# A change to a kernel

A Trainium2 kernel in raw Bass. Each change is traced through the code before it is run; then its result is given, and at the end why.

## The inputs

From the reference program:

~~~python
kernel_name = 'mk_vit_tower_cls_d1_tok_img1024_r4_669928'
~~~

The reference program's inputs, by name, type and shape:

~~~text
x: float32 [32, 256, 256, 1]
cls_tok: float32 [1, 1, 256]
L0_tok_Wa: float32 [1024, 1]
L0_tok_ba: float32 [1]
L0_tok_Wd1: float32 [3072, 3]
L0_tok_bd1: float32 [3]
L0_tok_Wd2: float32 [12288, 3]
L0_tok_bd2: float32 [3]
L0_tok_Wd3: float32 [49152, 3]
L0_tok_bd3: float32 [3]
L0_attn_R: float32 [256, 256]
L0_ffn_gate_w: float32 [8, 256]
L0_ffn_ln_gamma: float32 [256]
L0_ffn_ln_beta: float32 [256]
L0_ffn_fc1s: float32 [8, 1024, 256]
L0_ffn_b1s: float32 [8, 1024]
L0_ffn_fc2s: float32 [8, 256, 1024]
L0_ffn_b2s: float32 [8, 256]
~~~

## The kernel

This version passes the check below. Parts that the changes do not touch are left out, as marked.

~~~python
from contextlib import ExitStack
import concourse.bass as bass
from concourse import mybir
ALU = mybir.AluOpType
ACT = mybir.ActivationFunctionType
AX_X = mybir.AxisListType.X
F32 = mybir.dt.float32
F32R = mybir.dt.float32r
BF16 = mybir.dt.bfloat16
F16 = mybir.dt.float16
I32 = mybir.dt.int32
P = 128
NB = 32
# ... lines 14 to 16 left out
NT = 257
NE = 8
NF = 1024
KTOK = NB * NT // NE
NJ = 10
CG = 8
DG = D + NE
LEAF = 4
SLOTS = [P] * 8 + [KTOK - 8 * P]
CHUNKS = [(0, 3), (3, 6), (6, 9)]
TAIL_W = sum(SLOTS[6:])
# ... lines 28 to 40 stand in the diff
def build_program(nc, x, cls_tok, Wa, ba, Wd1, bd1, Wd2, bd2, Wd3, bd3, R, gate_w, gate_wT, gamma, beta,
                  fc1T, b1, fc2T, b2, b2T, const, out, debug=None):
    ctx = ExitStack()
    with ctx:
        def sb(name, shape, dt=F32):
            return ctx.enter_context(nc.sbuf_tensor(name, shape, dt))
        def sem(name):
            return ctx.enter_context(nc.semaphore(name))
        rows = nc.dram_tensor("rows", [NB * NT, DG], F32).ap()
        out_rows = out.rearrange("b t d -> (b t) d")
        bank = [ctx.enter_context(nc.psum_tensor(f"bank{i}", [P, 512], F32)) for i in range(8)]
        Zb, Hb, Tb, Rb, Sb, Pb, Ab0, Ab1 = bank
# ... lines 53 to 55 left out
        Lb = [bank[0], bank[1], bank[6]]
        RB = [{1: [bank[3 * h + k][:, 0:384] for k in range(3)], 3: [bank[3 * h + k][:, 384:480] for k in range(3)],
               2: [bank[6][:, 0:192], bank[6][:, 192:384], bank[7][:, 0:192]]} for h in range(NH)]
        RA = [bank[3 * h][:, 480:512] for h in range(NH)]
        C = sb("C", [P, NCONST])
        def cst(name):
            return C[:, CONST[name][0]:CONST[name][1]]
        ident = cst("ident")
# ... lines 64 to 74 left out
        sd0 = sb("sd0", [P, NB, NH])
        dm = sb("dm", [P, NB, NH])
        GV = sb("GV", [P, NH, 2, 4, NB])
        V = sb("V", [P, 2, NT])
        ge = sb("ge", [P, 2, NT])
# ... lines 80 to 92 stand in the diff
        need = sb("need", [P, 2])
        tot = sb("tot", [P, 2])
        beg = sb("beg", [P, 2])
        fin = sb("fin", [P, 2])
        begM = sb("begM", [P, 5, 2])
        finM = sb("finM", [P, 5, 2])
        TB = sb("TB", [P, 2, NT + 3], BF16)
        iot = sb("iot", [P, KTOK])
        ohu = sb("ohu", [P, KTOK], BF16)
        oh = sb("oh", [P, KTOK], BF16)
# ... lines 103 to 105 left out
        jk = sb("jk", [P, NT], BF16)
# ... lines 107 to 109 left out
        b2b = [sb(f"b2b{i}", [P, D]) for i in range(2)]
        ot = [sb(f"ot{i}", [P, D]) for i in range(2)]
        bn0 = sb("bn0", [P, NH, 6])
        bn1 = sb("bn1", [P, NH, 6])
        sg = sb("sg", [P, NE])
# ... lines 115 to 121 stand in the diff
        BIG = sb("BIG", [P, NB * NH * D])
        XS = BIG[:, :].rearrange("p (h g b c) -> p h g b c", h=NH, b=NB, c=CG)
        ARENA = sb("ARENA", [P, 10816])
        a = [0]
        def cut(n):
# ... lines 127 to 152 left out
        ET = [sb(f"ET{i}", [P, 2, NT]) for i in range(2)]
        GT = [sb(f"GT{i}", [P, 2, NE + NT]) for i in range(2)]
# ... lines 155 to 157 left out
        ST = [sb(f"ST{i}", [P, 16]) for i in range(2)]
# ... lines 159 to 184 left out
        WH = [[ctx.enter_context(nc.sbuf_tensor(f"w{l}{'hl'[i]}{eh}", [P, k, n], F32R)) for i in range(2)]
              for l, k, n in ((1, 2, NF), (2, 8, D)) for eh in range(2)]
        w1s, w2s = WH[0:2], WH[2:4]
        hT = [[ctx.enter_context(nc.sbuf_tensor(f"h{'hl'[i]}{p}", [P, 8, 384], F32R)) for i in range(2)]
              for p in range(2)]
        raw = ctx.enter_context(nc.sbuf_tensor("raw", [P, 2 * NF], F32))
        yT = [[ctx.enter_context(nc.sbuf_tensor(f"y{'hl'[i]}{p}", [P, 2, 384], F32R)) for i in range(2)]
              for p in range(2)]
        oT = ctx.enter_context(nc.sbuf_tensor("oT", [P, 2, TAIL_W], F32))
        ob = [ctx.enter_context(nc.sbuf_tensor(f"ob{i}", [P, D], F32)) for i in range(3)]
        yg = [ctx.enter_context(nc.sbuf_tensor(f"yg{i}", [P, 9, DG], F32)) for i in range(2)]
        names = """ld_const ld_x0 ld_x1 ld_x2 ld_x3 ld_par ld_band0 ld_band1 ld_band2 ld_band3 ld_bias ld_cls cvt wp wp_part wp_v rep lg_mm lg_m lg_r z_mm z_c z_e bw_t bw_c w8_mm w8 wide
# ... lines 197 to 203 stand in the diff
            if not isinstance(count, int) or count > 0:
                eng.wait_ge(s[name], count)
        def apart(eng):
            eng.nop(nofuse=True)
        LAG = 4
        UNROLL = 4
        W0, W1 = NE + 129, NE + NT
# ... lines 211 to 238 left out
        def place_bank(job, t):
            return bank[6 + t % 2] if isinstance(job.q, int) and job.q == 0 else bank[7]
        SLICES = range(NF // P)
# ... lines 242 to 246 left out
        def flat(weights, half):
            return weights[:, :, :].rearrange("p a b -> p (a b)")[:, half * NF:(half + 1) * NF]
# ... lines 249 to 279 left out
        def _(sp):
# ... lines 281 to 311 left out
            def emit(_t, _nxt, _a, _b, _c, _d, m):
                if m:
                    dst = out_img[bass.ds(m.n, 1), D:].rearrange("b (h p d) -> p (b h) d", h=NH, p=P)
                    sp.wait_ge(s["base"], m.n + 1)
# ... lines 316 to 320 left out
            def weights(el, eh, layer):
                q, e = el * 2 + eh, el + 4 * eh
                for half in range(2):
                    part = slice(half * NF, (half + 1) * NF)
                    after(sp, f"wlo{half}", q * 2 + layer)
                    sp.dma_start(raw[:, part], (fc1T, fc2T)[layer][bass.ds(e, 1), :, part].rearrange("e p c -> p (e c)"))\
                        .then_inc(s[f"wld{half}"], 16)
# ... lines 328 to 334 left out
            sp.wait_ge(s["gt_v"], 2)
            for h in range(NH):
                sp.dma_start(vt[:, :, h, :], GL[:, :, h, :]).then_inc(s["vt_st"], 16)
# ... lines 338 to 347 left out
        def _(po):
# ... lines 349 to 352 left out
            po.wait_ge(s["cls_d"], 1)
            po.wait_ge(s["zero"], 1)
            g.tensor_tensor(cst8[:, 3:4], cst8[:, 2:3], mhalf[:, 0:1], ALU.pow).then_inc(s["cls_p"], 1)
            def columns(m):
# ... lines 357 to 363 left out
                po.wait_ge(s["xc_l"], m.n + 1)
                g.tensor_tensor(dst[:, :, 0:64], L1[:, :, 0::2], L1[:, :, 1::2], ALU.add)
                g.tensor_tensor(dst[:, :, 64:128], L1[:, :, 0::2], L1[:, :, 1::2], ALU.subtract).then_inc(s["xc"], 1)
            def emit(t, nxt, _a, b, _c, d, m):
                st = ST[t.p]
                if d:
                    po.wait_ge(s["eg_ev"], d.n + 1)
                    apart(po)
                    g.tensor_copy(TEG[:, bass.ds(d.n, 1), :, :].rearrange("p b h e -> p (b h) e"), Ex[d.r][:, :, D:DG])\
                        .then_inc(s["teg"], 1)
                if m:
                    po.wait_ge(s["u"], m.n + 1)
                    apart(po)
                    g.tensor_copy(TUG[:, bass.ds(m.n, 1), :, :].rearrange("p b h e -> p (b h) e"), U[m.p][:, :, D:DG])\
                        .then_inc(s["tug"], 1)
                if b:
                    after(po, "hcE", b.n - 1)
                    po.wait_ge(s["st0"], b.n + 1)
                if m:
                    po.wait_ge(s["st1"], m.n + 1)
                apart(po)
                g.tensor_scalar(A6[:, 0:4], st[:, 1:8:2], EPS, None, ALU.add)
                g.tensor_scalar(nm[t.p][:, :], st[:, 0:8:2], -1.0, None, ALU.mult)
                g.tensor_scalar(A6[:, 4:6], st[:, 5:8:2], 1.0 + EPS, EPS * EPS, ALU.mult, ALU.add)\
                    .then_inc(s["var"], 1)
                po.wait_ge(s["var"], t.n + 1)
                g.tensor_tensor(st[:, 8:14], A6[:, :], mhalf[:, :], ALU.pow).then_inc(s["pow"], 1)
                po.wait_ge(s["pow"], t.n + 1)
                apart(po)
                g.tensor_tensor(N6[t.p][:, 0:4], st[:, 8:12], nm[t.p][:, :], ALU.mult)
                g.tensor_tensor(N6[t.p][:, 4:6], st[:, 12:14], nm[t.p][:, 2:4], ALU.mult)
# ... lines 395 to 398 left out
                if isinstance(t.n, int) and t.n == 0:
                    po.wait_ge(s["cls_d"], 2)
                    g.tensor_tensor(cpw[:, 2:4], cpw[:, 0:2], mhalf[:, 0:2], ALU.pow).then_inc(s["cls_p"], 1)
                if isinstance(t.n, int) and t.n == 2:
                    for q in range(2, 4):
                        po.wait_ge(s[f"ld_x{q}"], 16)
            for q in range(2):
                po.wait_ge(s[f"ld_x{q}"], 16)
            columns(Step(0, 0))
            po.wait_ge(s["st_set"], 2)
            steps(po, emit)
            def low(eh, q, layer, half):
                hi, lo = (w1s, w2s)[layer][eh]
# ... lines 412 to 419 stand in the diff
                eh, m = job.eh, SLOTS[t]
                po.wait_ge(s["ixd"], job.q * 9 + t + 1)
                apart(po)
                g.indirect_dma_start(out=yg[eh][0:m, t, :], out_offset=None, in_=rows,
                                     in_offset=tok(ap=idx[eh][0:m, t:t + 1], axis=0))\
                    .then_inc(s[f"gat{eh}{t // 3}"], 16)
            def keep_index(job):
                eh = job.eh
                if not isinstance(job.q, int) or job.q > 1:
                    for r in range(3):
                        po.wait_ge(s[f"scat{r}"], (job.q - 1) * 48)
                apart(po)
                g.tensor_copy(sidx[eh][:, 0:8], idx[eh][:, 0:8])
                g.tensor_copy(sidx[eh][0:SLOTS[8], 8:9], idx[eh][0:SLOTS[8], 8:9]).then_inc(s["idc"], 1)
            def scatter(job, t):
                m = SLOTS[t]
                po.wait_ge(s["omul"], job.q * 9 + t + 1)
                if t == 0:
                    po.wait_ge(s["idc"], job.q + 1)
                    for r in range(3):
                        after(po, f"scat{r}", job.q * 48)
                apart(po)
# ... lines 442 to 444 left out
            po.wait_ge(s["cls_st"], 48)
            for q in range(2):
                po.wait_ge(s[f"base_st{q}"], 16 * NB // 2)
                po.wait_ge(s[f"yp_st{q}"], 16 * NB // 2)
            po.wait_ge(s["vt_st"], 32)
# ... lines 450 to 472 left out
        def _(act):
# ... lines 474 to 478 left out
            A = nc.scalar
# ... lines 480 to 485 left out
            def mix_exp(i):
                act.wait_ge(s["z_c"], 3 * i + 3)
                A.activation(z2[:, i, 1:NJ], z2[:, i, 1:NJ], ACT.Exp)
                A.activation(z2[:, i, 0:1], zz[:, i, 0:1], ACT.Exp, scale=-1.0).then_inc(s["z_e"], 1)
# ... lines 490 to 495 left out
            def base_rows(m, h):
                if h == 0:
                    after(act, f"base_st{m.p}", m.h * 16)
                half = A.activation(Bs[m.p][:, h, :], H1[m.p][:, h, :], ACT.Identity,
                                    bias=N6[m.p][:, 2 + h:3 + h], scale=O1[m.p][:, h:h + 1])
                if h == 1:
                    half.then_inc(s["base"], 1)
            def emit(t, _nxt, _a, b, c, d, m):
                if isinstance(t.n, int) and t.n == EARLY + 7:
                    act.wait_ge(s["gt_c"], 6)
                    A.activation(GM[:, 0:EARLY, :, :], GL[:, 0:EARLY, :, :], ACT.Tanh).then_inc(s["gt_t"], 1)
                if isinstance(t.n, int) and t.n == 2:
                    act.wait_ge(s["cls_d"], 3)
                    A.activation(cgl[:, :], cgl[:, :], ACT.Tanh).then_inc(s["cls_a"], 1)
# ... lines 510 to 517 left out
                if d:
# ... lines 519 to 522 left out
                    A.activation(Pr[d.p][:, 0:129], Sb[:, KEYS[0][0]:KEYS[0][1]], ACT.Exp, bias=nmx[d.p][:, 0:1],
                                 accum_out=rsm[d.p][:, 0:1])
                    A.activation(Pr[d.p][:, 129:386], Sb[:, KEYS[1][0]:KEYS[1][1]], ACT.Exp, bias=nmx[d.p][:, 1:2],
                                 accum_out=rsm[d.p][:, 1:2]).then_inc(s["pexp"], 1)
# ... lines 527 to 529 left out
                if d:
                    after(act, "av", d.n - 1)
                    act.wait_ge(s["pt"], d.n + 1)
                    A.activation(PTS[d.p][:, :], Pb[:, 0:384], ACT.Copy).then_inc(s["pt_ev"], 1)
                if old:
                    base_rows(old, 1)
                if c:
                    act.wait_ge(s["er"], c.n + 1)
                    A.activation(GT[c.p][:, :, NE + 1:], Rb[:, :].rearrange("p (c t) -> p c t", c=2), ACT.Copy)\
                        .then_inc(s["er_ev"], 1)
                if b:
                    after(act, "av", b.n - 3)
                    act.wait_ge(s["nrm"], t.n + 1)
                    for h in range(NH):
                        last = A.activation(Ex[b.r][:, h, 0:D], hc[b.r][:, h, :], ACT.Identity,
                                            bias=N6[t.p][:, h:h + 1], scale=ST[t.p][:, 8 + h:9 + h])
                    last.then_inc(s["hcE"], 1)
                if m:
                    after(act, f"yp_st{m.p}", m.h * 16)
                    act.wait_ge(s["nrm"], t.n + 1)
                    for h in range(NH):
                        last = A.activation(Yp[m.p][:, h, :], H1[m.p][:, h, :], ACT.Identity,
                                            bias=N6[t.p][:, 4 + h:5 + h], scale=ST[t.p][:, 12 + h:13 + h])
                    last.then_inc(s["yp"], 1)
                if isinstance(t.n, int) and t.n == 4:
                    mix_table(1)
            steps(act, emit)
            for h in range(NH):
# ... lines 558 to 564 stand in the diff
                A.activation(flat(hi, half), raw[:, half * NF:(half + 1) * NF], ACT.Copy).then_inc(s["whi"], 1)
            def high_rows(job):
                act.wait_ge(s["yr"], job.j + 1)
                after(act, "hmm", (job.j - 1) * 8)
                for d in range(2):
                    last = A.activation(yT[job.p][0][:, d, 0:job.w], bank[2 + d][:, 0:job.w], ACT.Copy)
                last.then_inc(s["yhi"], 1)
# ... lines 572 to 577 stand in the diff
                act.wait_ge(s["hmm"], n)
                apart(act)
                A.activation(h[:, 0:cur.w], h[:, 0:cur.w], ACT.Gelu_apprx_tanh,
                             bias=b1s[:, bass.ds(cur.e, 1), f]).then_inc(s["hact"], 1)
                act.wait_ge(s["hact"], n)
                A.activation(hT[cur.p][0][:, f, 0:cur.w], h[:, 0:cur.w], ACT.Copy).then_inc(s["hhi"], 1)
            def weighed(prev, t):
# ... lines 585 to 593 left out
                A.activation(ob[t % 3][0:m, :], src, ACT.Copy,
                             scale=yg[prev.eh][0:m, t, bass.ds(prev.e + D, 1)]).then_inc(s["omul"], 1)
            def emit(prev, cur, nxt, _tiles):
                for f in SLICES:
                    if cur:
                        hidden(cur, f)
                    if cur and cur.q_next and cur.c != 1 and f in WHIGH_AT:
                        high(1 - cur.eh, cur.q + 1, cur.c // 2, WHIGH_AT.index(f))
                    if nxt and f == HIGH_AT:
                        high_rows(nxt)
                    if prev and prev.c < 2 and f in OB_AT:
                        weighed(prev, prev.t0 + OB_AT.index(f))
# ... lines 606 to 615 stand in the diff
        @block.tensor
        def _(pe):
            T = nc.tensor
            pe.wait_ge(s["ld_const"], 16)
            def repeat(lv, h, out_, k):
                r = D >> lv + 1
                if lv == 3:
                    w, src = cst("rep3")[0:32, h * P:(h + 1) * P], slice(0, 32)
                else:
                    w, src = cst(f"rep{lv}")[h * r:(h + 1) * r, :], slice(h * r, (h + 1) * r)
                return T.matmul(out_, w, (bandA[src, :] if k is None else band[lv][src, k, :]), start=True, stop=True)
# ... lines 627 to 643 left out
            def logits(i, n0, n1):
                for n in range(n0, n1):
# ... lines 646 to 649 left out
                    last = T.matmul(LG[i], WP[:, h, c * CG:(c + 1) * CG, :].rearrange("p c j -> p (c j)"),
# ... lines 651 to 691 left out
            def emit(t, _nxt, a, _b, c, d, _m):
# ... lines 693 to 703 left out
                if a:
                    after(pe, "q", a.n)
                    pe.wait_ge(s["wide"], a.n + 1)
                    pe.wait_ge(s["xc"], a.n + 1)
# ... lines 708 to 722 left out
                if d:
# ... lines 724 to 726 left out
                    for q, c0 in enumerate((1, 130, 258)):
                        last = T.transpose(Pb[:, q * P:(q + 1) * P], Pr[d.p][:, c0:c0 + P], ident)
# ... lines 729 to 734 left out
                if d:
                    after(pe, "u", d.n)
                    pe.wait_ge(s["pt_ev"], d.n + 1)
                    T.matmul(Ab[0][:, 0:DG], PTS[d.p][:, 0:P], Ex[d.r][:, 0, :], start=True, stop=True)
                    T.matmul(Ab[1][:, 0:DG], PTS[d.p][:, P:2 * P], Ex[d.r][:, 0, :], start=True, stop=False)
                    T.matmul(Ab[1][:, 0:DG], PTS[d.p][:, 2 * P:3 * P], Ex[d.r][:, 1, :], start=False, stop=True)\
                        .then_inc(s["av"], 1)
                if c:
                    after(pe, "pexp", c.n)
                    pe.wait_ge(s["er_ev"], c.n + 1)
                    for h, (c0, w) in enumerate(((0, W0), (W0, W1))):
                        for j in range(2):
                            T.matmul(Sb[:, c0:c0 + w], ET[c.p][:, j, 1 + h * P:1 + (h + 1) * P], GT[c.p][:, j, 0:w],
                                     start=(j == 0), stop=False)
                        last = T.matmul(Sb[:, c0 + w - P:c0 + w], identb[:, :], causalb[:, :], start=False, stop=True)
# ... lines 750 to 752 left out
            steps(pe, emit)
            pe.wait_ge(s["vsp_t"], 2)
            for h in range(NH):
                for eh in range(2):
                    q = 2 * h + eh
# ... lines 758 to 772 stand in the diff
            pe.wait_ge(s["tk_c"], 2)
            T.matmul(bank[4][:, 0:2], cst("before"), tot[:, :], start=True, stop=True).then_inc(s["tk_mm"], 1)
            def place(job, t):
                n, m = job.q * 9 + t, SLOTS[t]
                split = isinstance(job.q, int) and job.q == 0
                if t == 0:
                    pe.wait_ge(s["oh_first" if split else "ohd"], job.q + 1)
# ... lines 780 to 782 left out
                T.matmul(place_bank(job, t)[0:m, 0:NT + 3], oh[:, t * P:t * P + m], TB[:, job.eh, :], start=True,
                         stop=True).then_inc(s["smm"], 1)
            def turn(job):
                after(pe, "yt", job.j)
                pe.wait_ge(s[f"gat{job.eh}{job.c}"], 48 * (job.el + 1))
                for d in range(2):
                    for t in range(job.t0, job.t1):
                        m, at = SLOTS[t], (t - job.t0) * P
                        last = T.transpose(bank[2 + d][:, at:at + m], yg[job.eh][0:m, t, d * P:(d + 1) * P],
                                           ident[0:m, 0:m])
                last.then_inc(s["yt_t"], 1)
            def first(cur, f):
# ... lines 795 to 797 left out
                for n, (d, i, k) in enumerate((d, i, k) for d in range(2) for i, k in PARTS):
                    last = T.matmul(Lb[ring(cur, f)][:, 0:cur.w], w1s[cur.eh][i][:, d, f * P:(f + 1) * P],
                                    yT[cur.p][k][:, d, 0:cur.w], start=(n == 0), stop=(n == 5))
                last.then_inc(s["hmm"], 1)
            def token_term(prev, u, n):
# ... lines 803 to 810 left out
                mm = T.matmul(bank[4 + t % 2][:, 0:D], hT[prev.p][i][:, f, at:at + P], w2s[prev.eh][k][:, f, :],
# ... lines 812 to 814 left out
            def tail_term(prev, d, n):
# ... lines 816 to 820 left out
                mm = T.matmul(bank[4 + d][:, 0:TAIL_W], w2s[prev.eh][i][:, f, d * P:(d + 1) * P],
# ... lines 822 to 824 left out
            def tail_back(prev):
                pe.wait_ge(s["oev"], prev.q * 2 + 2)
                for d in range(2):
                    for t in range(prev.t0, prev.t1):
                        m, at = SLOTS[t], (t - prev.t0) * P
                        last = T.transpose(back_bank(t)[0:m, d * P:(d + 1) * P], oT[:, d, at:at + m], ident)
                last.then_inc(s["obk"], 1)
            def emit(prev, cur, nxt, tiles):
                if cur:
                    if cur.c == 0:
                        for half in range(2):
                            pe.wait_ge(s[f"wlo{half}"], cur.q * 2 + 1)
                    pe.wait_ge(s["yt"], cur.j + 1)
                for f in SLICES:
                    if cur:
                        first(cur, f)
                    if prev:
                        if prev.c == 0 and f == 0:
                            for half in range(2):
                                pe.wait_ge(s[f"wlo{half}"], prev.q * 2 + 2)
# ... lines 845 to 856 left out
                    turn(Job(0, 0))
            jobs(pe, emit)
        @block.vector
        def _(dve):
            v = nc.vector
# ... lines 862 to 868 stand in the diff
                B, sign = RB[h][lv], cst("sign")[:, lv - 1:lv]
                bs = bsum[h][lv]
                v.scalar_tensor_tensor(out=bs, in0=B[2], scalar=sign, in1=bs, op0=ALU.mult, op1=ALU.add)\
                    .then_inc(s["wp_part"], 1)
                parts[0] += 1
# ... lines 874 to 876 left out
                for q, op in ((0, ALU.add), (1, ALU.subtract)):
                    for u in range(1 << (lv - 1)):
                        last = v.scalar_tensor_tensor(out=dst[:, :, q, u, :], in0=B[0].rearrange("p (x j) -> p x j", j=3),
                                                      scalar=sign, in1=bs.rearrange("p (x j) -> p x j", j=3),
                                                      op0=ALU.mult, op1=op)
                return last
            for h in range(NH):
# ... lines 884 to 886 left out
                v.tensor_copy(WP[:, h, :, 0:1].rearrange("p (x u) j -> p x (u j)", u=8),
                              RA[h].unsqueeze(2).to_broadcast([P, 32, 8]))
# ... lines 889 to 893 left out
            def link(ins):
                k[0] += 1
                ins.then_inc(s["cls_t2"], 1)
                dve.wait_ge(s["cls_t2"], k[0])
            s["cls_t2"] = sem("cls_chain")
            link(v.bn_stats(cbn[:, :], clsb[:, :]))
            link(v.bn_aggr(cst8[:, 0:2], cbn[:, :]))
# ... lines 901 to 903 left out
            link(v.tensor_scalar(CX[:, 0:D], clsb[:, :], cst8[:, 0:1], cst8[:, 3:4], ALU.subtract, ALU.mult))
            for e in range(NE):
                last = v.tensor_tensor_reduce(out=junk[:, :], in0=CX[:, 0:D], in1=gwb[:, e, :], scale=1.0, scalar=0.0,
                                              op0=ALU.mult, op1=ALU.add, accum_out=CX[:, D + e:D + e + 1])
                last = link(last)
            link(v.tensor_tensor(ch[:, 0:D], clsb[:, :], CX[:, 0:D], ALU.add))
            v.tensor_copy(junk[:, 0:1], CX[:, 0:1]).then_inc(s["cls_t"], 1)
            def cls_logits(e0, e1):
                for e in range(e0, e1):
                    link(v.tensor_tensor_reduce(out=junk[:, :], in0=ch[:, 0:D], in1=gwb[:, e, :], scale=1.0, scalar=0.0,
                                                op0=ALU.mult, op1=ALU.add, accum_out=ch[:, D + e:D + e + 1]))
            def cls_stats():
                link(v.bn_stats(cbn[:, :], ch[:, 0:D]))
                cls_logits(4, NE)
                link(v.bn_aggr(cst8[:, 4:6], cbn[:, :]))
                v.tensor_scalar(cpw[:, 0:1], cst8[:, 5:6], EPS, None, ALU.add)
                v.tensor_scalar(cpw[:, 1:2], cst8[:, 5:6], 1.0 + EPS, EPS * EPS, ALU.mult, ALU.add).then_inc(s["cls_d"], 1)
            def cls_rows():
                dve.wait_ge(s["cls_p"], 2)
                link(v.tensor_scalar(cyp[:, :], ch[:, 0:D], cst8[:, 4:5], cpw[:, 2:3], ALU.subtract, ALU.mult))
                v.tensor_tensor(cbs[:, :], cyp[:, :], ch[:, 0:D], ALU.add)
                link(v.tensor_scalar(cgl[:, :], sg[:, :], cst8[:, 4:5], None, ALU.mult))
                link(v.tensor_tensor(cgl[:, :], ch[:, D:DG], cgl[:, :], ALU.subtract))
                link(v.tensor_scalar(cgl[:, :], cgl[:, :], cpw[:, 2:3], None, ALU.mult))
                v.tensor_scalar(cyp[:, :], ch[:, 0:D], cst8[:, 4:5], cpw[:, 3:4], ALU.subtract, ALU.mult)\
                    .then_inc(s["cls_d"], 1)
            def cls_gates():
                dve.wait_ge(s["cls_a"], 1)
# ... lines 932 to 938 stand in the diff
                                      vcls[32 * e:32 * e + 32, 4 * eh + e:4 * eh + e + 1])
            def logit_rows(i):
                dve.wait_ge(s["lg_mm"], i + 1)
                im = slice(i * HB, (i + 1) * HB)
                v.tensor_tensor(LM[:, im, :], LG[i].rearrange("p (b c) -> p b c", c=CG),
                                cst("diag")[0:CG * NJ, :].unsqueeze(1).to_broadcast([CG * NJ, HB, CG]), ALU.mult)\
# ... lines 945 to 949 left out
            def mix_in(i):
# ... lines 951 to 955 left out
                v.tensor_tensor(three(z2[:, i, 1:NJ]), three(zz[:, i, 1:NJ]),
                                mx3[:, i, :].unsqueeze(2).to_broadcast([HB, 3, 3]), ALU.subtract).then_inc(s["z_c"], 1)
            def mix_out(i):
                dve.wait_ge(s["z_e"], i + 1)
                v.tensor_reduce(mx3[:, i, :], three(z2[:, i, 1:NJ]), AX_X, ALU.add)
                link(v.tensor_scalar(ba1[:, i:i + 1], z2[:, i, 0:1], 1.0, None, ALU.add))
                v.reciprocal(mx3[:, i, :], mx3[:, i, :])
                link(v.reciprocal(ba1[:, i:i + 1], ba1[:, i:i + 1]))
                v.tensor_copy(bw[:, i, 0, :], ba1[:, i:i + 1].to_broadcast([HB, CG]))
                for l in range(3):
                    last = v.tensor_tensor(bw[:, i, 1 + 3 * l:4 + 3 * l, :],
                                           z2[:, i, 1 + 3 * l:4 + 3 * l].unsqueeze(2).to_broadcast([HB, 3, CG]),
                                           mx3[:, i, l:l + 1].unsqueeze(2).to_broadcast([HB, 3, CG]), ALU.mult)
                last.then_inc(s["bw_t"], 1)
            def mix_blocks(i):
                dve.wait_ge(s["z_mm"], 2 * i + 2)
                after(dve, "w8_mm", i)
                v.tensor_tensor(bw8[:, :, :], ZP[0:CG * NJ, 32:32 + HB].unsqueeze(2).to_broadcast([CG * NJ, HB, LEAF * CG]),
                                cst("mixed")[0:CG * NJ, :].unsqueeze(1).to_broadcast([CG * NJ, HB, LEAF * CG]), ALU.mult)\
# ... lines 975 to 992 left out
            def gate_terms(b0, b1, n):
# ... lines 994 to 996 left out
                v.tensor_tensor(GL[:, im, :, :], TUG[:, im, :, :], wide(col(b0, b1, 14, 16), b0, b1), ALU.mult)\
                    .then_inc(s["gt_c"], 1)
                dve.wait_ge(s["gt_c"], n + 1)
                v.tensor_tensor(sd0[:, im, :], sd0[:, im, :], col(b0, b1, 8, 10, 1, 1), ALU.mult).then_inc(s["gt_c"], 1)
# ... lines 1001 to 1003 left out
                dve.wait_ge(s["gt_c"], n + 2)
                v.tensor_tensor(TEG[:, im, :, :], TEG[:, im, :, :], wide(sd0[:, im, :], b0, b1), ALU.mult)\
                    .then_inc(s["gt_c"], 1)
            def gate_sums(b0, b1, n):
                im = slice(b0, b1)
                dve.wait_ge(s["gt_c"], n + 3)
                v.tensor_tensor(GL[:, im, :, :], GL[:, im, :, :], TEG[:, im, :, :], ALU.add).then_inc(s["gt_c"], 1)
                dve.wait_ge(s["gt_c"], n + 4)
                v.tensor_tensor(GL[:, im, :, :], GL[:, im, :, :], GM[:, im, :, :], ALU.add).then_inc(s["gt_c"], 1)
            def gate_scaled(b0, b1, n):
                im = slice(b0, b1)
                dve.wait_ge(s["gt_c"], n + 5)
                v.tensor_tensor(GL[:, im, :, :], GL[:, im, :, :], wide(col(b0, b1, 10, 12), b0, b1), ALU.mult)\
                    .then_inc(s["gt_c"], 1)
            def gate_values(b0, b1, n):
                dve.wait_ge(s["gt_t"], n)
# ... lines 1020 to 1022 left out
                last.then_inc(s["vsp_t"], 1)
            def operators(m):
# ... lines 1025 to 1027 left out
                v.tensor_tensor(OP[m.p].rearrange("p g (r k) -> p g r k", k=CG),
                                blocks.unsqueeze(2).to_broadcast([P, LEAF, P // CG, CG]),
                                cst("blocks").rearrange("p (r k) -> p r k", k=CG).unsqueeze(1)
                                .to_broadcast([P, LEAF, P // CG, CG]), ALU.mult).then_inc(s["wide"], 1)
            dve.wait_ge(s["w8"], 1)
            operators(Step(0, 0))
            def emit(t, nxt, a, b, c, d, m):
# ... lines 1035 to 1086 left out
                if d:
# ... lines 1088 to 1097 left out
                    for h in range(NH):
                        last = v.scalar_tensor_tensor(out=H1[d.p][:, h, :], in0=U[d.p][:, h, 0:D],
                                                      scalar=st_next[:, 14 + h:15 + h], in1=hc[d.r][:, h, :],
                                                      op0=ALU.mult, op1=ALU.add)
                    last.then_inc(s["h1"], 1)
                if c:
# ... lines 1104 to 1107 left out
                    for h, (k0, k1) in enumerate(KEYS):
# ... lines 1109 to 1131 left out
            gate_sums(EARLY, NB, 6)
            gate_scaled(EARLY, NB, 6)
            gate_values(EARLY, NB, 2)
            for h in range(NH):
                v.tensor_scalar(GL[:, :, h, :], GM[:, :, h, :], 1.0, 0.5, ALU.add, ALU.mult).then_inc(s["gt_v"], 1)
# ... lines 1137 to 1184 stand in the diff
                last = v.tensor_scalar(eq[:, eh, :], V[:, eh, :], Tf[:, eh:eh + 1], None, ALU.is_equal, ALU.add,
                                       accum_out=tot[:, eh:eh + 1])
            last.then_inc(s["tk_c"], 1)
            dve.wait_ge(s["tk_c"], 1)
            for eh in range(2):
                last = v.tensor_tensor_scan(sc[:, eh, :], one[:, :], eq[:, eh, :], 0.0, ALU.mult, ALU.add)
            dve.wait_ge(s["tk_mm"], 1)
            v.tensor_scalar(need[:, :], bank[2][:, 0:2], -1.0, float(KTOK), ALU.mult, ALU.add)
            link(v.tensor_copy(mm2[:, :], bank[3][:, 0:2]))
            link(v.tensor_tensor(need[:, :], need[:, :], mm2[:, :], ALU.subtract))
            for eh in range(2):
                last = v.scalar_tensor_tensor(out=eq[:, eh, :], in0=sc[:, eh, :], scalar=need[:, eh:eh + 1],
                                              in1=eq[:, eh, :], op0=ALU.is_le, op1=ALU.mult)
            link(last)
            link(v.tensor_tensor(ge[:, :, :], ge[:, :, :], eq[:, :, :], ALU.add))
            for eh in range(2):
                last = v.tensor_tensor_scan(sc[:, eh, :], one[:, :], ge[:, eh, :], 0.0, ALU.mult, ALU.add)
            link(last)
            v.tensor_copy(tot[:, :], sc[:, :, NT - 1]).then_inc(s["tk_c"], 1)
            v.tensor_tensor(TB[:, :, 0:NT], sc[:, :, :], ge[:, :, :], ALU.subtract)
            v.tensor_copy(TB[:, :, NT:NT + 1], cst("batch").unsqueeze(1).to_broadcast([P, 2, 1]))
            dve.wait_ge(s["tk_mm"], 2)
            link(v.tensor_scalar(beg[:, :], bank[4][:, 0:2], 1.0, None, ALU.mult))
            v.tensor_tensor(fin[:, :], beg[:, :], tot[:, :], ALU.add)
            link(v.tensor_copy(TB[:, :, NT + 1], beg[:, :]))
            link(v.tensor_copy(mm2[:, :], TB[:, :, NT + 1]))
            link(v.tensor_tensor(TB[:, :, NT + 2], beg[:, :], mm2[:, :], ALU.subtract))
            for e in range(2):
                last = v.tensor_tensor((begM, finM)[e][:, :, :], (beg, fin)[e][:, :].unsqueeze(1).to_broadcast([P, 5, 2]),
                                       cst("owner").unsqueeze(2).to_broadcast([P, 5, 2]), ALU.mult)
# ... lines 1215 to 1218 left out
            def one_hot(job, c0=0, c1=KTOK, begun="ohu", done="ohd"):
                after(dve, "smm", job.q * 9)
                v.tensor_scalar(ohu[:, c0:c1], iot[:, c0:c1], begM[:, bass.ds(job.el, 1), job.eh], None, ALU.is_ge)\
                    .then_inc(s[begun], 1)
                dve.wait_ge(s[begun], job.q + 1)
                v.scalar_tensor_tensor(out=oh[:, c0:c1], in0=iot[:, c0:c1], scalar=finM[:, bass.ds(job.el, 1), job.eh],
                                       in1=ohu[:, c0:c1], op0=ALU.is_lt, op1=ALU.mult).then_inc(s[done], 1)
            def place(job, t):
# ... lines 1227 to 1235 left out
                v.tensor_copy(SM[0:m, t, :], B[0:m, NT:NT + 3]).then_inc(s["row"], 1)
# ... lines 1237 to 1240 left out
                v.tensor_scalar(jk[0:m, :], B[0:m, 0:NT], rk[0:m, t:t + 1], None, ALU.is_le, ALU.add,
                                accum_out=pos[0:m, t:t + 1]).then_inc(s["smc"], 1)
# ... lines 1243 to 1313 left out
def constants():
    import numpy as np
    c = np.zeros((P, NCONST), np.float32)
    def put(name, a):
        c[:a.shape[0], CONST[name][0]:CONST[name][1]] = a
    put("ident", np.eye(P))
    haar, scale = np.zeros((P, P)), np.zeros(P)
    level = np.zeros(P, int)
    at = 0
    for lv, low in ((3, True), (3, False), (2, False), (1, False)):
        n = 1 << lv
        for y in range(P >> lv):
# ... lines 1326 to 1328 left out
            scale[at] = 1.0 / n
            level[at] = 0 if low else {3: 1, 2: 2, 1: 3}[lv]
            at += 1
    q = np.arange(P)
    own, img = q // NB, q % NB
    same = own[:, None] == own[None, :]
    put("same", same)
    put("before", same & (img[:, None] < img[None, :]))
    put("causal", np.where(q[None, :] <= q[:, None], 0.0, MASKED))
    put("sign", np.stack([1.0 - 2.0 * ((q >> (lv - 1)) & 1) for lv in (1, 2, 3)], 1))
    put("slot", q[:, None] + P * np.arange(9)[None, :])
    put("batch", img[:, None])
    m = np.arange(CG * NJ)
    put("diag", (m // NJ)[:, None] == np.arange(CG)[None, :])
    lvl = np.array([3] + [3] * 3 + [2] * 3 + [1] * 3)
    put("pick", ((m % NJ)[:, None] == np.arange(NJ)[None, :]) * (0.5 ** lvl)[None, :])
    first = {1: 1, 2: 4, 3: 7}
    mixed = np.zeros((NJ, CG, LEAF, CG))
    for g in range(LEAF):
        for p in range(P):
            r = level[p]
# ... lines 1350 to 1355 left out
            else:
                j = first[g] + 1
            row = haar[p, 0:CG]
            mixed[j, :, g, :] += (1 / 8, 1 / 8, 1 / 4, 1 / 2)[g] * scale[p] * np.outer(row, row)
    mixed[:, :, 0, :], mixed[:, :, 1, :] = mixed[:, :, 0, :] + mixed[:, :, 1, :], mixed[:, :, 0, :] - mixed[:, :, 1, :]
# ... lines 1361 to 1369 stand in the diff
    put("rep3", np.concatenate([q[:32, None] == 16 * h + (q[None, :] >> 3) for h in range(NH)], 1))
    return c
def kernel(x, cls_tok, L0_tok_Wa, L0_tok_ba, L0_tok_Wd1, L0_tok_bd1, L0_tok_Wd2, L0_tok_bd2, L0_tok_Wd3, L0_tok_bd3,
           L0_attn_R, L0_ffn_gate_w, L0_ffn_ln_gamma, L0_ffn_ln_beta, L0_ffn_fc1s, L0_ffn_b1s, L0_ffn_fc2s, L0_ffn_b2s):
    import numpy as np
    import concourse.bacc as bacc
    from concourse.bass_utils import run_bass_kernel_spmd
    def lay(a, *shape):
        return np.ascontiguousarray(a).reshape(shape)
    arrays = {
        "x": lay(np.asarray(x).reshape(NB, NH, P, D // CG, CG).transpose(2, 1, 3, 0, 4), P, NB * NH * D),
        "cls_tok": np.asarray(cls_tok),
        "Wa": np.asarray(L0_tok_Wa), "ba": np.asarray(L0_tok_ba),
        "Wd1": np.asarray(L0_tok_Wd1), "bd1": np.asarray(L0_tok_bd1),
        "Wd2": np.asarray(L0_tok_Wd2), "bd2": np.asarray(L0_tok_bd2),
        "Wd3": np.asarray(L0_tok_Wd3), "bd3": np.asarray(L0_tok_bd3),
        "R": lay(np.asarray(L0_attn_R).T, D, D),
        "gate_w": np.asarray(L0_ffn_gate_w),
        "gate_wT": lay(np.asarray(L0_ffn_gate_w).T.reshape(2, P, NE).transpose(1, 0, 2), P, 2, NE),
        "gamma": lay(np.asarray(L0_ffn_ln_gamma).reshape(2, P).T, P, 2),
        "beta": lay(np.asarray(L0_ffn_ln_beta).reshape(2, P).T, P, 2),
        "fc1T": lay(np.asarray(L0_ffn_fc1s).transpose(0, 2, 1).reshape(NE, 2, P, NF).transpose(0, 2, 1, 3), NE, P, 2 * NF),
        "b1": lay(np.asarray(L0_ffn_b1s).reshape(NE, 8, P).transpose(2, 0, 1), P, NE, 8),
        "fc2T": lay(np.asarray(L0_ffn_fc2s).transpose(0, 2, 1).reshape(NE, 8, P, D).transpose(0, 2, 1, 3), NE, P, 8 * D),
        "b2": np.asarray(L0_ffn_b2s),
        "b2T": lay(np.asarray(L0_ffn_b2s).reshape(NE, 2, P).transpose(2, 0, 1), P, NE, 2),
        "const": constants(),
    }
    arrays = {k: np.ascontiguousarray(a) for k, a in arrays.items()}
# ... lines 1399 to 1401 left out
    out = nc.dram_tensor("out_0", (NB, NT, D), F32, kind="ExternalOutput").ap()
# ... lines 1403 to 1405 left out
~~~

## The check

Each version is built for the chip and then run in the instruction-level simulator with its race detector on. The run must end, and the outputs must be finite and agree with the reference within bounds. A version can fail by a data race, a semaphore race, a deadlock, NaN or inf, wrong values, a read of memory that it has not written, or a refusal by the build. The simulator fills memory that was never written with NaN and refuses most reads of bytes that still belong to an earlier tile. The race detector takes semaphore waits and drains, with what follows from them, as order. Queue order serves between TensorE's matmuls and transposes, except in the row-tile case below; on another engine it does not order a compute instruction's write after an earlier compute instruction's read, whatever the distance. It also counts as data races, when nothing orders them, two engines on one PSUM bank and 32-partition quadrant, reads included; two matmuls from different row tiles of one tiling mode into one bank and quadrant; and two Pool instructions in which different Q7 cores both read or both write the same 16 partitions, the cores being counted from each operand's start partition. A wait on an engine's compute instruction covers its earlier compute instructions. Most reads of SBUF or PSUM bytes last written under another tensor's name are refused, padding included.

## Change 1, to the kernel above

~~~diff
--- before.py
+++ after.py
@@ -28,13 +28,13 @@
 EPS = 1e-5
 MASKED = -1.0e9
 PARTS = ((0, 0), (0, 1), (1, 0))
-BITS = 26
+ROUNDS = 12
 EARLY = 28
 CONST = {}
 _at = 0
 for _name, _n in [("ident", P), ("same", P), ("before", P), ("causal", P),
                   ("sign", 3), ("slot", 9), ("batch", 1), ("diag", CG), ("pick", NJ), ("fold", P), ("mixed", 4 * CG), ("blocks", P),
-                  ("owner", 5), ("rep1", P), ("rep2", P), ("rep3", 2 * P), ("halves", 2 * BITS)]:
+                  ("owner", 5), ("rep1", P), ("rep2", P), ("rep3", 2 * P), ("levels", 5 * ROUNDS + 3)]:
     CONST[_name] = (_at, _at + _n)
     _at += _n
 NCONST = _at
@@ -80,13 +80,19 @@
         eq = sb("eq", [P, 2, NT])
         sc = sb("sc", [P, 2, NT])
         one = sb("one", [P, NT])
-        Tv = sb("Tv", [P, 2])
-        Tc = [sb(f"Tc{i}", [P, 2]) for i in range(2)]
-        TR = [sb(f"TR{i}", [P, 2]) for i in range(2)]
+        T4 = [[sb(f"T4{eh}{i}", [P, 4]) for i in range(2)] for eh in range(2)]
+        N4 = [sb(f"N4{eh}", [P, 4]) for eh in range(2)]
+        passed = [sb(f"passed{eh}", [P, 1]) for eh in range(2)]
+        Tl = sb("Tl", [P, 2])
+        T2 = [sb(f"T2{eh}", [P, 2]) for eh in range(2)]
         Tf = sb("Tf", [P, 2])
-        kcol = sb("kcol", [P, 2])
+        kcol = sb("kcol", [P, 4])
+        cnd = [sb(f"cnd{eh}", [P, 2], F16) for eh in range(2)]
+        cna = [sb(f"cna{eh}", [P, 2], F16) for eh in range(2)]
+        samen = sb("samen", [P, P], F16)
+        sgn = [sb(f"sgn{i}", [P, NT], BF16) for i in range(4)]
+        pas = sb("pas", [P, 4])
         gelu0 = sb("gelu0", [P, 1])
-        cnt = [sb(f"cnt{i}", [P, 1], F16) for i in range(2)]
         sameh = sb("sameh", [P, P], F16)
         mm2 = sb("mm2", [P, 2])
         cgt = sb("cgt", [P, 2])
@@ -115,7 +121,7 @@
         vcls = sb("vcls", [P, NE])
         cbs = sb("cbs", [P, D])
         cyp = sb("cyp", [P, D])
-        halves = bank[5][:, 0:2 * BITS]
+        levelp = bank[5][:, 0:5 * ROUNDS + 3]
         phase = ExitStack()
         def sb(name, shape, dt=F32):
             return phase.enter_context(nc.sbuf_tensor(name, shape, dt))
@@ -197,7 +203,7 @@
             cls_d cls_p cls_a cls_t et0 et_cls g_cls cls_st cls_g zero
             xc xc_l z_done i4 inv q st0_b st0 var pow nrm st_set hcE et et_ev er er_ev eg_ev sm nmax pexp pt pt_ev av u h1 rv
             st1_b st1 tug teg base yp tab base_st0 base_st1 yp_st0 yp_st1
-            gt_c gt_t gt_v vt_st vsp_t vsp halves thr0 thr1 tc cn0 cn1 t_tried0 t_tried1 t_range0 t_range1 tk_c tk_mm oh_begun oh_first
+            gt_c gt_t gt_v vt_st vsp_t vsp levels v_set thr0 thr1 tc by_v0 by_v1 by_a0 by_a1 pass0 pass1 next0 next1 try0 try1 tlo0 tlo1 tf0 tf1 tk_c tk_mm oh_begun oh_first
             ohd smm smc ixc ixd wld0 wld1 bld0 bld1 whi wlo0 wlo1 hhi hlo yhi yr gat00 gat01 gat02 gat10 gat11 gat12 yt_t yt hmm hact om oadd omul omt oev obk scat0 scat1 scat2 idc""".split()
         s = {n: sem(n) for n in names}
         def after(eng, name, count):
@@ -412,8 +418,12 @@
                 po.wait_ge(s["whi"], (q * 2 + layer) * 2 + half + 1)
                 rest = g.tensor_tensor(flat(lo, half), raw[:, half * NF:(half + 1) * NF], flat(hi, half), ALU.subtract)
                 rest.then_inc(s[f"wlo{half}"], 1)
+            po.wait_ge(s["gt_v"], 2)
             for layer in range(2):
                 for half in range(2):
+                    po.wait_ge(s[f"wld{half}"], (layer + 1) * 16)
+                    g.tensor_copy(flat((w1s, w2s)[layer][0][0], half), raw[:, half * NF:(half + 1) * NF])\
+                        .then_inc(s["whi"], 1)
                     low(0, 0, layer, half)
             tok = bass.IndirectOffsetOnAxis
             def gather(job, t):
@@ -558,7 +568,7 @@
                 base_rows(Step(0, NB - 1), h)
             act.wait_ge(s["pt"], NB)
             act.wait_ge(s["pt_ev"], NB)
-            A.activation(halves, cst("halves"), ACT.Copy).then_inc(s["halves"], 1)
+            A.activation(levelp, cst("levels"), ACT.Copy).then_inc(s["levels"], 1)
             def high(eh, q, layer, half):
                 hi = (w1s, w2s)[layer][eh][0]
                 act.wait_ge(s[f"wld{half}"], (q * 2 + layer + 1) * 16)
@@ -572,6 +582,16 @@
             act.wait_ge(s["gt_c"], 12)
             A.activation(GM[:, EARLY:NB, :, :], GL[:, EARLY:NB, :, :], ACT.Tanh).then_inc(s["gt_t"], 1)
             A.activation(gelu0[:, :], GM[:, 0, 0, 0:1], ACT.Gelu_apprx_tanh)
+            act.wait_ge(s["v_set"], 1)
+            for r in range(ROUNDS):
+                for eh in range(2):
+                    after(act, f"try{eh}", r)
+                    for j, k in enumerate((1, 3)):
+                        tried = T4[eh][r % 2] if r else cst("levels")
+                        with nc.allow_low_precision(reason="sums of 257 signs are exact in 16 bits"):
+                            last = A.activation(sgn[2 * eh + j][:, :], V[:, eh, :], ACT.Sign, bias=tried[:, k:k + 1], scale=-1.0,
+                                                accum_out=cna[eh][:, j:j + 1])
+                    last.then_inc(s[f"by_a{eh}"], 1)
             def hidden(cur, f):
                 n = cur.j * 8 + f + 1
                 h = Lb[ring(cur, f)]
@@ -606,10 +626,6 @@
                     if prev and prev.c == 2 and f == BACK_AT:
                         for t in range(prev.t0, prev.t1):
                             weighed(prev, t)
-            act.wait_ge(s["xc"], NB)
-            for layer in range(2):
-                for half in range(2):
-                    high(0, 0, layer, half)
             act.wait_ge(s["ld_par"], 112)
             high_rows(Job(0, 0))
             jobs(act, emit)
@@ -758,15 +774,23 @@
                     last = T.transpose(bank[0][:, q * P:(q + 1) * P],
                                        GV[:, h, eh, :, :].rearrange("p e b -> p (e b)"), ident)
             last.then_inc(s["vsp"], 1)
-            for n in range(BITS):
+            for r in range(ROUNDS):
                 for eh in range(2):
-                    after(pe, f"t_tried{eh}", n - 1)
-                    total = bank[1 + 2 * eh + n % 2][:, 0:1]
-                    T.matmul(total, cst("same"), kcol[:, 0:1], start=True, stop=False)
-                    pe.wait_ge(s[f"cn{eh}"], n + 1)
-                    T.matmul(total, sameh[:, :], cnt[eh][:, :], start=False, stop=True).then_inc(s[f"thr{eh}"], 1)
+                    after(pe, f"pass{eh}", r - 1)
+                    total = bank[1 + 2 * eh + r % 2]
+                    T.matmul(total[:, 0:3], cst("same"), kcol[:, 0:3], start=True, stop=False)
+                    pe.wait_ge(s[f"by_v{eh}"], r + 1)
+                    T.matmul(total[:, 2:3], sameh[:, :], cnd[eh][:, 0:1], start=False, stop=False)
+                    pe.wait_ge(s[f"by_a{eh}"], r + 1)
+                    T.matmul(total[:, 0:2], samen[:, :], cna[eh][:, :], start=False, stop=True).then_inc(s[f"thr{eh}"], 1)
             for eh in range(2):
-                pe.wait_ge(s[f"t_tried{eh}"], BITS)
+                pe.wait_ge(s[f"pass{eh}"], ROUNDS - 1)
+                total = bank[1 + 2 * eh + ROUNDS % 2]
+                T.matmul(total[:, 0:2], cst("same"), kcol[:, 2:4], start=True, stop=False)
+                pe.wait_ge(s[f"by_v{eh}"], ROUNDS + 1)
+                T.matmul(total[:, 0:2], sameh[:, :], cnd[eh][:, :], start=False, stop=True).then_inc(s[f"thr{eh}"], 1)
+            for eh in range(2):
+                pe.wait_ge(s[f"pass{eh}"], ROUNDS + 1)
             pe.wait_ge(s["tk_c"], 1)
             T.matmul(bank[2][:, 0:2], cst("same"), cgt[:, :], start=True, stop=True)
             T.matmul(bank[3][:, 0:2], cst("before"), tot[:, :], start=True, stop=True).then_inc(s["tk_mm"], 1)
@@ -862,7 +886,9 @@
             dve.wait_ge(s["ld_const"], 16)
             v.tensor_copy(identb[:, :], ident)
             v.tensor_scalar(sameh[:, :], cst("same"), 8.0, None, ALU.mult)
-            v.memset(kcol[:, :], -8.0 * (KTOK - 0.5) / NB)
+            v.tensor_scalar(samen[:, :], cst("same"), -4.0, None, ALU.mult)
+            v.memset(kcol[:, 0:2], 4.0 * NT - 8.0 * (KTOK - 0.5) / NB)
+            v.memset(kcol[:, 2:4], -8.0 * (KTOK - 0.5) / NB)
             v.tensor_copy(causalb[:, :], cst("causal")).then_inc(s["cvt"], 1)
             parts = [0]
             def weights_as_image(lv, h):
@@ -932,7 +958,6 @@
                 v.tensor_scalar(vcls[:, :], cgl[:, :], 1.0, 0.5, ALU.add, ALU.mult).then_inc(s["cls_g"], 1)
                 dve.wait_ge(s["cls_g"], 1)
                 v.memset(one[:, :], 1.0)
-                v.memset(Tc[0][:, :], 1.0)
                 for e in range(4):
                     for eh in range(2):
                         v.tensor_copy(V[32 * e:32 * e + 32, eh, 0:1],
@@ -1137,48 +1162,63 @@
             dve.wait_ge(s["vsp"], 1)
             last = v.tensor_copy(V[:, :, 1:NT].rearrange("p a (h t) -> p a h t", h=NH),
                                  bank[0][:, :].rearrange("p (h a t) -> p a h t", h=NH, a=2))
-            link(last)
-            def tried(n, eh):
-                return TR[eh][:, 1:2] if n == BITS - 1 else Tc[n % 2][:, eh:eh + 1]
-            def search_range(n, eh):
-                after(dve, f"t_tried{eh}", n)
-                base = Tv[:, eh:eh + 1] if n == BITS - 1 else tried(n, eh)
-                v.tensor_scalar(TR[eh][:, :], halves[:, 2 * n:2 * n + 2], base, None, ALU.add)\
-                    .then_inc(s[f"t_range{eh}"], 1)
-            def count(n, eh):
-                after(dve, f"t_tried{eh}", n)
-                if n == BITS - 1:
-                    dve.wait_ge(s[f"t_range{eh}"], BITS)
-                v.tensor_scalar(ge[:, eh, :], V[:, eh, :], tried(n, eh), None, ALU.is_ge, ALU.add,
-                                accum_out=cnt[eh][:, :]).then_inc(s[f"cn{eh}"], 1)
-            def decide(n, eh):
-                best = {BITS - 2: Tv, BITS - 1: Tf}.get(n, Tc[(n + 1) % 2])
-                dve.wait_ge(s[f"t_range{eh}"], n + 1)
-                dve.wait_ge(s[f"thr{eh}"], n + 1)
-                v.tensor_scalar(best[:, eh:eh + 1], bank[1 + 2 * eh + n % 2][:, 0:1], TR[eh][:, 0:1], TR[eh][:, 1:2],
-                                ALU.max, ALU.min).then_inc(s[f"t_tried{eh}"], 1)
-            dve.wait_ge(s["halves"], 1)
-            search_range(0, 0)
-            count(0, 0)
-            count(0, 1)
-            for n in range(BITS - 2):
-                decide(n, 0)
-                search_range(n, 1)
-                count(n + 1, 0)
-                decide(n, 1)
-                search_range(n + 1, 0)
-                count(n + 1, 1)
-            decide(BITS - 2, 0)
-            search_range(BITS - 2, 1)
-            search_range(BITS - 1, 0)
-            count(BITS - 1, 0)
-            decide(BITS - 2, 1)
-            search_range(BITS - 1, 1)
-            count(BITS - 1, 1)
+            last.then_inc(s["v_set"], 1)
+            dve.wait_ge(s["v_set"], 1)
+            def level(r):
+                return levelp[:, 4 * r:4 * r + 4]
+            def distance(r):
+                return levelp[:, 4 * ROUNDS + r:4 * ROUNDS + r + 1]
+            def tries(r, eh):
+                return T4[eh][r % 2] if r else cst("levels")
+            def count(r, eh):
+                after(dve, f"try{eh}", r)
+                v.tensor_scalar(ge[:, eh, :], V[:, eh, :], tries(r, eh)[:, 2:3], None, ALU.is_ge, ALU.add,
+                                accum_out=cnd[eh][:, 0:1]).then_inc(s[f"by_v{eh}"], 1)
+                if r < ROUNDS - 1:
+                    v.tensor_scalar(N4[eh][:, :], level(r + 1), tries(r, eh)[:, 0:1], None, ALU.add)\
+                        .then_inc(s[f"next{eh}"], 1)
+            def thresholds_passed(r, eh, n):
+                dve.wait_ge(s[f"thr{eh}"], r + 1)
+                v.tensor_scalar(pas[:, 0:n], bank[1 + 2 * eh + r % 2][:, 0:n], 0.0, None, ALU.is_ge, ALU.add,
+                                accum_out=passed[eh][:, :]).then_inc(s[f"pass{eh}"], 1)
+                dve.wait_ge(s[f"pass{eh}"], r + 1)
+            def decide(r, eh):
+                thresholds_passed(r, eh, 3)
+                dve.wait_ge(s[f"next{eh}"], r + 1)
+                v.scalar_tensor_tensor(out=T4[eh][(r + 1) % 2][:, :], in0=distance(r).to_broadcast([P, 4]),
+                                       scalar=passed[eh][:, :], in1=N4[eh][:, :], op0=ALU.mult, op1=ALU.add)\
+                    .then_inc(s[f"try{eh}"], 1)
+            def last_places(eh):
+                thresholds_passed(ROUNDS - 1, eh, 3)
+                v.scalar_tensor_tensor(out=Tl[:, eh:eh + 1], in0=distance(ROUNDS - 1), scalar=passed[eh][:, :],
+                                       in1=tries(ROUNDS - 1, eh)[:, 0:1], op0=ALU.mult, op1=ALU.add)\
+                    .then_inc(s[f"tlo{eh}"], 1)
+                dve.wait_ge(s[f"tlo{eh}"], 1)
+                v.tensor_scalar(T2[eh][:, :], levelp[:, 5 * ROUNDS:5 * ROUNDS + 2], Tl[:, eh:eh + 1], None, ALU.add)\
+                    .then_inc(s[f"tlo{eh}"], 1)
+                dve.wait_ge(s[f"tlo{eh}"], 2)
+                for k in range(2):
+                    last = v.tensor_scalar(ge[:, eh, :], V[:, eh, :], T2[eh][:, k:k + 1], None, ALU.is_ge, ALU.add,
+                                           accum_out=cnd[eh][:, k:k + 1])
+                last.then_inc(s[f"by_v{eh}"], 1)
+            def found(eh):
+                thresholds_passed(ROUNDS, eh, 2)
+                v.scalar_tensor_tensor(out=Tf[:, eh:eh + 1], in0=levelp[:, 5 * ROUNDS + 2:5 * ROUNDS + 3],
+                                       scalar=passed[eh][:, :], in1=Tl[:, eh:eh + 1], op0=ALU.mult, op1=ALU.add)\
+                    .then_inc(s[f"tf{eh}"], 1)
+            dve.wait_ge(s["levels"], 1)
             for eh in range(2):
-                decide(BITS - 1, eh)
+                count(0, eh)
+            for r in range(ROUNDS - 1):
+                for eh in range(2):
+                    decide(r, eh)
+                    count(r + 1, eh)
             for eh in range(2):
-                dve.wait_ge(s[f"t_tried{eh}"], BITS)
+                last_places(eh)
+            for eh in range(2):
+                found(eh)
+            for eh in range(2):
+                dve.wait_ge(s[f"tf{eh}"], 1)
             for eh in range(2):
                 v.tensor_scalar(ge[:, eh, :], V[:, eh, :], Tf[:, eh:eh + 1], None, ALU.is_gt, ALU.add,
                                 accum_out=cgt[:, eh:eh + 1])
@@ -1361,9 +1401,8 @@
     put("mixed", mixed.reshape(NJ * CG, LEAF * CG))
     put("fold", m[:, None] % CG == q[None, :] % CG)
     put("blocks", q[:, None] // CG == q[None, :] // CG)
-    for n in range(BITS):
-        lo, hi = {BITS - 2: (0.5 ** n, 0.0), BITS - 1: (0.0, 0.5 ** n)}.get(n, (0.5 ** (n + 1), 0.5 ** (n + 1)))
-        c[:, CONST["halves"][0] + 2 * n], c[:, CONST["halves"][0] + 2 * n + 1] = -lo, hi
+    levels = [k * 0.25 ** (r + 1) for r in range(ROUNDS) for k in range(4)] + [0.25 ** (r + 1) for r in range(ROUNDS)]
+    put("levels", np.tile(np.array(levels + [0.5 ** 25, 0.5 ** 24, 0.5 ** 25]), (P, 1)))
     put("owner", own[:, None] == np.arange(5)[None, :])
     put("rep1", q[:, None] % 64 == q[None, :] >> 1)
     put("rep2", q[:64, None] % 32 == q[None, :] >> 2)
~~~

### Trace

1. Hunks in order.
- `BITS` 26 becomes `ROUNDS` 12; constant "halves" (52 columns) becomes "levels" (63).
- Search buffers: `T4`, `N4`, `passed`, `Tl`, `T2`, `cnd`, `cna`, `samen`, `sgn` x4, `pas`; `kcol` widens to 4.
- `levelp` is `bank[5][:, 0:63]`.
- Semaphores: `levels`, `v_set`, `by_v*`, `by_a*`, `pass*`, `next*`, `try*`, `tlo*`, `tf*`.
- Pool: waits `gt_v`, copies the first expert's high weights, increments `whi`.
- ACT: writes `levelp`, counts signs over 12 rounds, loses its first four `high` calls and its `xc` wait.
- PE: rounds in banks 1 to 4, a closing round.
- DVE: `samen`, `kcol`, the new search; `Tc` memset removed.
- Host: `put("levels", ...)`.

2. Constants. 4*12+12+3 = 63 columns, matching `5 * ROUNDS + 3`. `level(r)` takes 4r to 4r+3, `distance(r)` column 48+r, and the last three columns are 60 to 62. 63 fp32 fit one 2 KiB bank. Growth per partition is about 2 KiB of `sgn` plus small tiles; the total cannot be formed from the printed lines.

3. Is Pool's weight copy ordered? For layer 0, half 0, Pool waits `wld0` >= 16, copies `raw` to the high tile, increments `whi` to 1, and `low` waits `whi` >= 1 before reading it. The fourth trip reaches 4. A GpSimd copy and subtract between SBUF tensors are legal. SP reloads `raw` only after `wlo{half}`, whose increment sits on `low`, after the copy in Pool's queue.

4. Can ACT's later `high` (q = 1) also feed `whi` while Pool waits for 4? Its load needs only `wlo0` >= 2, which does not cover half 1. But ACT reaches it after `high_rows(Job(0, 0))`, which waits `yr`; that follows `turn`, which waits `gat00` >= 48. Gathers are issued by Pool after its fourth `low`, so Pool's wait is already past. The increments cannot mix.

5. Does the copy overwrite memory still used by the earlier phase? Pool waits `gt_v` >= 2. DVE reaches that after `gate_values(EARLY, NB, 2)`, which waits the second `gt_t`; ACT issues that Tanh after its last `base_rows`. The removed `wait_ge(s["xc"], NB)` protected against Pool's own reads, and the chain through `nrm`, ACT and `gt_v` covers them. The storing DMAs and SP's waits are in left-out lines.

6. PE round 0, eh 0: the first matmul writes `bank[1][:, 0:3]` with `start=True`, then column 2 adds `sameh` times `cnd`, and columns 0 and 1 add `samen` times `cna`. The bits of all three columns are set by the first, so each accumulates. Round 1 uses bank 2, round 2 bank 1 after `pass0` >= 1, which is DVE's read of round 0. Round 11 uses banks 2 and 4. The closing round uses banks 1 and 3 after `pass` >= 11, the read of round 10. Later writes to banks 2 and 3 wait `pass` >= 13. No bank is shared by two engines at once.

7. Arithmetic. KTOK is 1028. `kcol[:, 0:2]` is 1028 - 256.875 = 771.125; over 32 partitions 24676. With ACT's sum of sign(T - V), 4*NT - 4*sum is 8 times the count of V >= T, with half weight at a tie. The comparison is thus 8*(count - 1027.5) >= 0. Column 2 agrees. A failed tie leaves `Tl` one 2^-24 below, which the last threshold recovers. Values hold.

8. Double buffers. `decide(r)` writes `T4[eh][(r+1)%2]`, last read in round r-1. It has waited `thr{eh}` >= r+1, which follows `by_a` and `by_v` of round r. `N4` is read by `decide(r)` and rewritten in `count(r+1)` after `try{eh}` >= r+1. `passed` is rewritten only after `try` or `tlo` was waited on. `pas` is shared by both halves, but each writer is followed at once by `dve.wait_ge(s[f"pass{eh}"], r + 1)`. These close.

9. ACT. `act.wait_ge(s["v_set"], 1)` covers `V`, column 0 included, as an earlier DVE write. Rounds wait `try{eh}` >= r. The two signs of one trip write `sgn[2 * eh + j]`, separate tiles, and separate columns of `cna`; the next round's writes come behind `try`. Nothing overlaps here.

10. `last_places(0)`: `tlo0` reaches 1, then 2, each waited on. Then the loop over k issues
`v.tensor_scalar(ge[:, eh, :], V[:, eh, :], T2[eh][:, k:k + 1], None, ALU.is_ge, ALU.add, accum_out=cnd[eh][:, k:k + 1])`
twice. Both trips write the same 257 fp32 of `ge[:, 0, :]` on all partitions. The `cnd` columns differ, but `ge` does not. Only the second carries an increment, `last.then_inc(s[f"by_v{eh}"], 1)`. Does anything order the second write after the first?

11. No wait, drain or semaphore stands between them. The Trainium skill's VectorE page describes a DRAIN after each op but says it is not a data-visibility fence. The race detector takes waits and drains as order, and queue order only for TensorE. The kernel elsewhere waits for exactly this pattern: in the class-token loop each `tensor_tensor_reduce` into `junk` is linked although its accumulator columns are disjoint. `pas` gets a wait after each write, and `sgn` gets separate tiles. The explicit rule names a write after an earlier read, not two writes, so some doubt remains. `last_places(1)` repeats the pair on `ge[:, 1, :]`.

12. Termination. `by_v` counts 12 + 1 = 13 and PE waits 13; `pass` counts 12 + 1 = 13; `next` reaches 11 and `decide(10)` waits 11; `try` reaches 11 and `count(11)` waits 11. `tf` reaches 1. No cycle is seen. DVE operands: each instruction has at most one PSUM tensor input, with `N4`, `T4` or `Tl` in SBUF. The later `is_gt` write of `ge` is behind `thr` >= 13.

13. Forecast. Weights, banks, counts and values close on the printed lines. The remaining fault is the pair of unsynchronised writes to `ge[:, eh, :]` in `last_places`, present on every schedule, and met first at eh 0. A data race is expected; the main doubt is whether two DVE writes in queue order are reported.

Verdict before the run: it fails with a data race (chance of passing: 42 in 100).

### Result

The version failed with a data race.

~~~text
RaceCondition: Single-core race (core 0)
WRITE(ge) without proper synchronization with prior op WRITE(ge) which is DVE instruction #957, but this WRITE is only synchronized with DVE instructions through #956.
Prior Instruction I-8799 : DVE TensorScalarPtr wait:S[tlo0]>=2 out=[dt.float32@ge_set:[[514, 128], [1, 257]], dt.float16@cnd0_set:[[2, 128], [1, 1]]] in=[dt.float32@V_set:[[514, 128], [1, 257]], dt.float32@T20_set:[[2, 128], [1, 1]]] op0=AluOpType.is_ge reverse0=False op1=AluOpType.add reverse1=False apply_transpose=False is_tensor_scalar_addr=False is_scalar_tensor_tensor=False is_tensor_tensor_scan=False negate_second_output=False 
Current Instruction I-8800 : DVE TensorScalarPtr out=[dt.float32@ge_set:[[514, 128], [1, 257]], dt.float16@cnd0_set+1:[[2, 128], [1, 1]]] in=[dt.float32@V_set:[[514, 128], [1, 257]], dt.float32@T20_set+1:[[2, 128], [1, 1]]] op0=AluOpType.is_ge reverse0=False op1=AluOpType.add reverse1=False apply_transpose=False is_tensor_scalar_addr=False is_scalar_tensor_tensor=False is_tensor_tensor_scan=False negate_second_output=False  update:S[by_v0]++1
~~~

## Trying a fix

Steps 10 and 11 found it: I-8799 and I-8800 are the two trips of `last_places(0)`, both writing `ge`, with synchronization only through DVE #956, not #957. A repair needs separate outputs; `eq` is free until `is_equal`. Eh 1 shares the cure.

~~~diff
--- before.py
+++ after.py
@@ -1199,5 +1199,5 @@
                 dve.wait_ge(s[f"tlo{eh}"], 2)
                 for k in range(2):
-                    last = v.tensor_scalar(ge[:, eh, :], V[:, eh, :], T2[eh][:, k:k + 1], None, ALU.is_ge, ALU.add,
+                    last = v.tensor_scalar((ge, eq)[k][:, eh, :], V[:, eh, :], T2[eh][:, k:k + 1], None, ALU.is_ge, ALU.add,
                                            accum_out=cnd[eh][:, k:k + 1])
                 last.then_inc(s[f"by_v{eh}"], 1)
~~~

The two trips now write different tiles and different columns of `cnd`, so neither needs the other's completion. The later `is_gt` and `is_equal` writes follow the `tf0` and `tf1` waits, which cover both trips. No count or allocation changes. Remaining risks are a use of `eq` in left-out lines and a hidden fault in the weight copies or final threshold values; both look smaller than the chance of success. Chance of passing: 85 in 100.

The patched version passed the check.

The pass confirms that separate scratch outputs remove the overlap in both halves and that no further fault stops the simulator; it was not run on a chip. The patch cures the race and adds no wait. Separate outputs were a choice and not a need: an increment on the first trip and a wait for it before the second would also have ordered the two writes. It gives up no part of the change, but makes `eq` a scratch tile until `is_equal`. The `is_equal` write must therefore stay behind the scratch write; the waits on `thr0` and `thr1` in `found` already order it, and those for `tf0` and `tf1` come after them. The printed lines show no second place to mend.

## Why change 1 failed

The check's rule decides this: waits and drains give order, and queue order serves only between TensorE instructions. The run shows that the rule covers two writes as well.

In the kernel before the change, `count` wrote each half of `ge` once per trial, behind `after(dve, f"t_tried{eh}", n)`.

By the code a chip would compute the same answer: the bytes of `ge` are not read before the `is_gt` instruction rewrites them, and the two counts go to separate columns. The patch therefore changes no value that the printed lines read.

The trace in hindsight. The forecast was right, and by the real cause. Step 10 found the pair of writes and step 11 the absent wait. The message settles step 11's open doubt: two DVE writes in queue order are reported. The patched version's pass settles, for the simulator, that no second fault follows. Recounted from the code, step 2's 63 columns, step 7's 24676, step 6's banks and step 12's counts hold. Step 4 rested on left-out lines, the increment of `yr` and the calls of `gather`; step 5 left the storing DMAs open. The trace did not ask whether `ge` is read between the writes; it is not.

To carry over. When one instruction on an engine other than TensorE becomes a loop that keeps several accumulator columns, check that the full-width scratch output also differs per trip or is separated by a wait or a drain, even if nothing reads it.
